# A change to a kernel

A Trainium2 kernel in raw Bass. Each change is traced through the code before it is run; then its result is given, and at the end why.

## The inputs

From the reference program:

~~~python
kernel_name = 'mk_conv_preact_d1_conv_nchw64_3bdc3f'
_drawn_inputs = setup_inputs
def setup_inputs(seed: int = 0):
    np.random.seed(seed)
    _w = jnp.asarray
    def _rec_inputs():
        import jax
        import jax.numpy as jnp
        _gk = jax.random.key(seed)
        x = -7.791e-05 + 0.5477 * jax.random.normal(jax.random.fold_in(_gk, 1), (16, 64, 256, 256), jnp.float32)
        return x
    x = _rec_inputs()
    def _L0_conv_setup():
        import jax, jax.numpy as jnp
        import numpy as np
        EPS = 0.001
        key = jax.random.key(seed)
        k1, k2 = jax.random.split(key)
        B, C, W, H = (16, 64, 256, 256)
        x = jax.random.normal(k1, (B, C, W, H), dtype=jnp.float32)
        keep = (jax.random.uniform(k2, (B, W, H)) < 0.3).astype(jnp.float32)
        x = x * keep[:, None, :, :]
        return {'x': x}
    _L0_conv_all = _L0_conv_setup()
    _L0_conv_in = {k: v for k, v in _L0_conv_all.items() if k in ()}
    del _L0_conv_all
    return {
        "x": x,
    }
def setup_inputs(seed=0):
    import zlib
    import numpy as np
    out = dict(_drawn_inputs(seed))
    spreads = {}
    factors = {}
    for name, (base, spread) in spreads.items():
        noise = np.random.default_rng([zlib.crc32(name.encode()), seed]).standard_normal(out[name].shape)
        drawn = base * np.exp(spread * noise) if base else spread * noise
        out[name] = jnp.asarray(drawn.astype(out[name].dtype))
    for name, factor in factors.items():
        out[name] = (out[name] * factor).astype(out[name].dtype)
    return out
~~~

## The kernel

This version passes the check below. Lines that stand in the diff are not repeated here, as marked.

~~~python
from contextlib import ExitStack
import concourse.bass as bass
from concourse import mybir
ALU = mybir.AluOpType
ACT = mybir.ActivationFunctionType
F32 = mybir.dt.float32
U8 = mybir.dt.uint8
I32 = mybir.dt.int32
AX_X = mybir.AxisListType.X
P = 128
GROUPS = 32
# ... lines 12 to 52 stand in the diff
            return ctx.enter_context(nc.sbuf_tensor(name, shape, dt))
        def psum(name, shape):
# ... lines 55 to 112 stand in the diff
        counted = sem("counted")
        flag_ready = sem("flag_ready")
        mask_given = sem("mask_given")
        mask_spread = sem("mask_spread")
        tile_loaded = sem("tile_loaded")
        tile_step = sem("tile_step")
# ... lines 119 to 140 stand in the diff
            for j in range(TILES):
# ... lines 142 to 181 stand in the diff
            pool.wait_ge(consts_ready, 5)
            pool.affine_select(out=unit_matrix, in_=unit_matrix, compare_op=ALU.is_equal, fill=0.0, base=0,
                               pattern=[[-1, P]], channel_multiplier=1).then_inc(consts_ready, 1)
# ... lines 185 to 233 stand in the diff
        def _(pe):
            def small(n, out_, lhsT, rhs, start=True, stop=True):
                pe.wait_ge(small_in, n)
                nc.tensor.matmul(out_, lhsT, rhs, start=start, stop=stop).then_inc(small_out, 1)
# ... lines 238 to 254 stand in the diff
                        m = u * ADDS + flushed.index(i)
# ... lines 256 to 276 stand in the diff
            V = nc.vector
            steps = [0]
            def note(ins):
                steps[0] += 1
                ins.then_inc(dve_step, 1)
                return steps[0]
# ... lines 283 to 371 stand in the diff
                if done >= 2:
# ... lines 373 to 406 stand in the diff
                link(V.reciprocal(inv_total, inv_total))
                dve.wait_ge(mask_spread, 16 * MASK_MOVES)
                def then(k, ins):
                    ins.then_inc(tile_step, 1)
                    dve.wait_ge(tile_step, k)
# ... lines 412 to 441 stand in the diff
                        tile_g(1, u, a, k + 1)
                        then(k + 2, V.tensor_scalar(tile_b, tile_a, bn_mean[:, bass.ds(u, 1)], None, ALU.subtract))
                        then(k + 3, V.tensor_tensor(tile_a, tile_b, mask[:, a, :], ALU.mult))
# ... lines 445 to 468 stand in the diff
                        tile_g(2, u, a, k + 1)
                        then(k + 2, V.tensor_scalar(tile_b, mask[:, a, :], -1.0, 1.0, ALU.mult, ALU.add))
                        dve.wait_ge(tile_stored, u * (HALVES * 16) + (a + 1) * 16)
                        then(k + 3, V.scalar_tensor_tensor(out=tile_y, in0=mask[:, a, :], scalar=all_inv[:, bass.ds(u, 1)],
                                                           in1=tile_b, op0=ALU.mult, op1=ALU.add))
                        then(k + 4, V.tensor_tensor(tile_b, tile_a, tile_y, ALU.mult))
                        then(k + 5, V.tensor_tensor(tile_y, tile_b, tile_x, ALU.add))
                        dve.sem_inc(tile_used, 1)
                        dve.sem_inc(tile_out, 1)
            dve.wait_ge(flag_ready, 1)
            any_left_out = dve.value_load(left_out[0:1, 0:1], min_val=0, max_val=B * W * H)
            with dve.If(any_left_out > 0):
                general()
            dve.nop()
def kernel(x):
    import numpy as _np
    import concourse.bacc as _bacc
    from concourse.bass_utils import run_bass_kernel_spmd as _run
    nc = _bacc.Bacc("TRN2", target_bir_lowering=False, num_devices=1)
    a = _np.ascontiguousarray(x)
    x_dram = nc.dram_tensor("in_x_dram", a.shape, mybir.dt.from_np(a.dtype), kind="ExternalInput").ap()
    out_dram = nc.dram_tensor("out_0_dram", a.shape, F32, kind="ExternalOutput").ap()
    norm_conv_kernel(nc, x_dram, out_dram)
    r = _run(nc, [{"in_x_dram": a}], core_ids=[0])
    return r.results[0]["out_0_dram"]
~~~

## The check

Each version is built for the chip and then run in the instruction-level simulator with its race detector on. The run must end, and the outputs must be finite and agree with the reference within bounds. A version can fail by a data race, a semaphore race, a deadlock, NaN or inf, wrong values, a read of memory that it has not written, or a refusal by the build. The simulator fills memory that was never written with NaN and refuses most reads of bytes that still belong to an earlier tile.

## Change 1, to the kernel above

~~~diff
--- before.py
+++ after.py
@@ -12,41 +12,37 @@
 GN_EPS = 1e-5
 BN_EPS = 1e-3
 BLK = 512
-SUB_BLOCKS = 2
-OUT_SUBS = 2
 HALVES = 2
-RING = 5
+TILE_IMAGES = 4
+RING = 10
 G_BUFS = 3
 FLUSH_BANKS = 3
 KEPT_BANKS = 4
-STORE_PARTS = 2
-STATS = 6
+TRIPLE = 3
 def norm_conv_kernel(nc: bass.Bass, x: bass.AP, out: bass.AP):
     B, C, W, H = x.shape
     UNITS = GROUPS
     UNIT_C = C // GROUPS
-    IMAGES = B // HALVES
-    Q = P // IMAGES
-    PARTS = Q // UNIT_C
-    N = W * H // PARTS
+    ROWS = P // UNIT_C
+    N = W * H // ROWS
     BLOCKS = N // BLK
-    SUB = SUB_BLOCKS * BLK
-    TILES = UNITS * HALVES
-    TILE_SUBS = N // SUB
-    UNIT_SUBS = HALVES * TILE_SUBS
-    OUT = OUT_SUBS * SUB
-    TILE_OUTS = N // OUT
-    PART = N // STORE_PARTS
-    PART_OUTS = PART // OUT
-    ROWS = P // UNIT_C
-    assert UNIT_C == 2 and SUB_BLOCKS == 2 and Q == 16 and ROWS * SUB_BLOCKS == P
-    EVERY = UNIT_SUBS // KEPT_BANKS
-    kept = [i for i in range(UNIT_SUBS) if i % EVERY == EVERY - 1]
-    flushed = [i for i in range(UNIT_SUBS) if i not in kept]
+    UNIT_TILES = B // TILE_IMAGES
+    TILES = UNITS * UNIT_TILES
+    TILE_N = TILE_IMAGES * N
+    TILE_BLOCKS = TILE_IMAGES * BLOCKS
+    UNIT_BLOCKS = B * BLOCKS
+    BLOCK_STATS = 2 * TRIPLE
+    FOLDS = 2 * BLOCKS
+    FOLD_N = BLK // 2
+    assert UNIT_C == 2 and BLOCKS == 2 and ROWS * BLOCKS == P and RING * TILE_N == 10 * 4096
+    EVERY = B // KEPT_BANKS
+    kept = [i for i in range(B) if i % EVERY == EVERY - 1]
+    flushed = [i for i in range(B) if i not in kept]
     ADDS = len(flushed)
     SMALLS = 4
-    x_rows, out_rows = (t.rearrange("b c w h -> b (c w h)").rearrange("(a i) (u q n) -> a u q i n", a=HALVES, u=UNITS, q=Q)
-                        for t in (x, out))
+    pool_images = [i for i in range(B) if i % 3 == 2]
+    act_images = [i for i in range(B) if i not in pool_images]
+    x_rows, out_rows = (t.rearrange("b c w h -> b (c w h)").rearrange("b (u p n) -> u p b n", u=UNITS, p=P) for t in (x, out))
     ctx = ExitStack()
     with ctx:
         def sb(name, shape, dt=F32):
@@ -55,58 +51,62 @@
             return ctx.enter_context(nc.psum_tensor(name, shape, F32))
         def sem(name):
             return ctx.enter_context(nc.semaphore(name))
-        slots = sb("slots", [P, RING * N])
-        g = sb("g", [P, G_BUFS, SUB])
+        slots = sb("slots", [P, RING * TILE_N])
+        g = sb("g", [P, G_BUFS, N])
         sums = sb("sums", [P, ADDS, BLK])
-        stats = sb("stats", [P, HALVES, BLOCKS * STATS])
-        mv = sb("mv", [P, HALVES, 2])
-        group_mean = sb("group_mean", [P, TILES])
-        group_rstd = sb("group_rstd", [P, TILES])
-        out_scale = sb("out_scale", [P, TILES])
-        out_bias = sb("out_bias", [P, TILES])
-        pairs = sb("pairs", [P, 9, HALVES])
-        dev, second, std, half, guess, newton, minus_mean, z, var_g = (pairs[:, i, :] for i in range(9))
-        shifted = sb("shifted", [P, HALVES])[:, :]
-        square = sb("square", [P, HALVES])[:, :]
-        col = sb("col", [P, 8])
-        z_sum, bn_std, bn_half, bn_guess, bn_newton, bn_inv, n_max, inv_total = (col[:, i:i + 1] for i in range(8))
+        stats = sb("stats", [P, 2, UNIT_BLOCKS * BLOCK_STATS])
+        group_mean = sb("group_mean", [P, UNITS * B])
+        group_rstd = sb("group_rstd", [P, UNITS * B])
+        group_bias = sb("group_bias", [P, 2, B])
+        out_scale = sb("out_scale", [P, 2, B])
+        out_bias = sb("out_bias", [P, 2, B])
+        dev = sb("dev", [P, B, FOLDS])
+        spread = sb("spread", [P, B, FOLDS])
+        by_image = sb("by_image", [P, 6, B])
+        var, std, half, guess, newton, rstd_square = (by_image[:, i, :] for i in range(6))
+        col = sb("col", [P, 11])
+        (z_sum, shifted_sum, var_sum, bn_std, bn_half, bn_guess, bn_newton, bn_inv, n_max, inv_total, bn_mean_col) = (
+            col[:, i:i + 1] for i in range(11))
         eps = sb("eps", [P, 2])
         group_avg = sb("group_avg", [P, P])
         chan_avg = sb("chan_avg", [P, P])
-        ones = sb("ones", [P, P])
         pair_sum = sb("pair_sum", [P, ROWS])
-        image_of_row = sb("image_of_row", [P, IMAGES])
-        unit_matrix = slots[:, (RING - 1) * N:(RING - 1) * N + P]
+        unit_matrix = slots[:, (RING - 1) * TILE_N:(RING - 1) * TILE_N + P]
         not_zero = sb("not_zero", [P, 2, BLK], U8)
-        n_part = sb("n_part", [P, UNIT_SUBS])
+        n_part = sb("n_part", [P, B])
         n_row = sb("n_row", [P, 1])[:, :]
         left_out = sb("left_out", [1, 1], I32)
-        tile_x, tile_a, tile_b, held, tile_y = (slots[:, i * N:(i + 1) * N] for i in range(5))
-        mask = held[:, 0:N // 2].bitcast(U8).rearrange("p (a n) -> p a n", a=HALVES)
-        mask_rows = held[:, N // 2:3 * N // 4].bitcast(U8).rearrange("p (k n) -> p k n", k=UNIT_SUBS)
-        tables = held[:, 3 * N // 4:3 * N // 4 + 6 * TILES].rearrange("p (i t) -> p i t", i=6)
-        tile_sums, first_g, first_work, with_pad, first_square, table_work = (tables[:, i, :] for i in range(6))
-        by_unit = held[:, 7 * N // 8:7 * N // 8 + 8 * UNITS].rearrange("p (i t) -> p i t", i=8)
-        total, bn_mean, bn_var, all_std, all_half, all_guess, all_newton, all_inv = (by_unit[:, i, :] for i in range(8))
-        few = held[:, 15 * N // 16:15 * N // 16 + 64]
-        n_rows, pad, has_pad, first_row = few[:, 0:2], few[:, 2:4], few[:, 4:6], few[:, 6:7]
-        n_diag = few[:, 16:16 + B].rearrange("p (a i) -> p a i", a=HALVES)
+        HALF = B // HALVES * N
+        tile_x, tile_a, tile_b, held, tile_y = (slots[:, i * HALF:(i + 1) * HALF] for i in range(5))
+        mask = held[:, 0:HALF // 2].bitcast(U8).rearrange("p (a n) -> p a n", a=HALVES)
+        mask_rows = held[:, HALF // 2:3 * HALF // 4].bitcast(U8).rearrange("p (k n) -> p k n", k=B)
+        first_g = held[:, 6144:6144 + UNITS * B]
+        first_work = held[:, 6656:6656 + UNITS * B]
+        tile_sums = held[:, 7168:7168 + UNITS * HALVES]
+        by_unit = held[:, 7232:7232 + 10 * UNITS].rearrange("p (i t) -> p i t", i=10)
+        (total, from_pad, bn_mean, bn_var, all_std, all_half, all_guess, all_newton, all_inv, both) = (
+            by_unit[:, i, :] for i in range(10))
+        few = held[:, 7680:7680 + 3 * B + 1]
+        pad, has_pad, n_image, first_row = few[:, 0:B], few[:, B:2 * B], few[:, 2 * B:3 * B], few[:, 3 * B:3 * B + 1]
         flush = [psum(f"flush{i}", [P, BLK]) for i in range(FLUSH_BANKS)]
         stay = [psum(f"stay{i}", [P, BLK]) for i in range(KEPT_BANKS)]
         small_ps = psum("small_ps", [P, BLK])
-        mean_ps, var_ps, bn_mean_ps, bn_var_ps = (small_ps[:, 0:2], small_ps[:, 2:4], small_ps[:, 4:5], small_ps[:, 5:6])
+        mean_ps, var_ps = (small_ps[:, i * B * FOLDS:(i + 1) * B * FOLDS] for i in range(2))
+        bn_mean_ps, bn_var_ps, count_ps = (small_ps[:, 128 + i:129 + i] for i in range(3))
         consts_ready = sem("consts_ready")
         matrices_ready = sem("matrices_ready")
         loaded = [sem(f"loaded{i}") for i in range(RING)]
-        stored = [[sem(f"stored{i}_{k}") for k in range(STORE_PARTS)] for i in range(RING)]
+        stored = [sem(f"stored{i}") for i in range(RING)]
         summed = sem("summed")
         dve_step = sem("dve_step")
         small_in = sem("small_in")
         small_out = sem("small_out")
+        sqrt_in = sem("sqrt_in")
         sqrt_out = sem("sqrt_out")
         rstd_ready = sem("rstd_ready")
         scale_ready = sem("scale_ready")
-        g_ready = sem("g_ready")
+        g_by_act = sem("g_by_act")
+        g_by_pool = sem("g_by_pool")
         g_summed = sem("g_summed")
         added = sem("added")
         out_ready = sem("out_ready")
@@ -119,22 +119,34 @@
         tile_used = sem("tile_used")
         tile_out = sem("tile_out")
         tile_stored = sem("tile_stored")
-        CONSTS, MATRICES = 8, 3 + Q
+        CONSTS, MATRICES = 8, 1
+        HALF_IMAGES = B // HALVES
         SUM_STEPS, SQUARE_STEPS, OUT_STEPS = 3, 4, 5
-        MASK_MOVES = UNIT_C * SUB_BLOCKS
-        def in_ring(j, first=0, n=N):
-            at = j % RING * N
-            return slots[:, at + first:at + first + n]
-        def in_dram(rows, j, first=0, n=N):
-            return rows[j % HALVES, j // HALVES, :, :, first:first + n]
-        def as_rows(v):
-            return v
+        MASK_MOVES = UNIT_C * BLOCKS
+        GENERAL_TILES = UNITS * HALVES
+        def in_ring(j):
+            at = j % RING * TILE_N
+            return slots[:, at:at + TILE_N].rearrange("p (i n) -> p i n", i=TILE_IMAGES)
+        def in_dram(rows, j):
+            i = j % UNIT_TILES * TILE_IMAGES
+            return rows[j // UNIT_TILES, :, i:i + TILE_IMAGES, :]
+        def image_in_ring(u, i):
+            return in_ring(u * UNIT_TILES + i // TILE_IMAGES)[:, i % TILE_IMAGES, :]
+        def triples(u):
+            return stats[:, u % 2, :].rearrange("p (i f t) -> p i f t", i=B, t=TRIPLE)
         def wait_for_load(engine, j):
             engine.wait_ge(loaded[j % RING], 16 * (j // RING + 1))
+        def wait_for_g(engine, u, i):
+            if i in pool_images:
+                engine.wait_ge(g_by_pool, u * len(pool_images) + pool_images.index(i) + 1)
+            else:
+                engine.wait_ge(g_by_act, u * len(act_images) + act_images.index(i) + 1)
+        def wait_for_g_buffer(engine, n):
+            if n >= G_BUFS:
+                engine.wait_ge(g_summed, (n + 1 - G_BUFS) * BLOCKS)
         def wait_for_all_stores(engine):
             for j in range(TILES - RING, TILES):
-                for k in range(STORE_PARTS):
-                    engine.wait_ge(stored[j % RING][k], 16 * (j // RING + 1))
+                engine.wait_ge(stored[j % RING], 16 * (j // RING + 1))
         block = ctx.enter_context(nc.Block())
         @block.sync
         def _(sp):
@@ -142,40 +154,39 @@
                 if j == RING - 1:
                     sp.wait_ge(matrices_ready, MATRICES)
                 if j >= RING:
-                    for k in range(STORE_PARTS):
-                        sp.wait_ge(stored[j % RING][k], 16 * (j // RING))
-                sp.dma_start(as_rows(in_ring(j)), in_dram(x_rows, j)).then_inc(loaded[j % RING], 16)
+                    sp.wait_ge(stored[j % RING], 16 * (j // RING))
+                sp.dma_start(in_ring(j), in_dram(x_rows, j)).then_inc(loaded[j % RING], 16)
             sp.wait_ge(flag_ready, 1)
             any_left_out = sp.value_load(left_out[0:1, 0:1], min_val=0, max_val=B * W * H)
             wait_for_all_stores(sp)
             with sp.If(any_left_out > 0):
                 sp.wait_ge(mask_given, 1)
                 for c in range(UNIT_C):
-                    for k in range(SUB_BLOCKS):
-                        into = mask[c * ROWS:(c + 1) * ROWS, :, :].rearrange("p a (m k n) -> p (a m) k n", k=SUB_BLOCKS, n=BLK)
-                        sp.dma_start(into[:, :, k, :],
-                                     mask_rows[k * ROWS:(k + 1) * ROWS, :, :]).then_inc(mask_spread, 16)
+                    for k in range(BLOCKS):
+                        into = mask[c * ROWS:(c + 1) * ROWS, :, :].rearrange("p a (i k n) -> p (a i) k n", k=BLOCKS, n=BLK)
+                        sp.dma_start(into[:, :, k, :], mask_rows[k * ROWS:(k + 1) * ROWS, :, :]).then_inc(mask_spread, 16)
+                def half_in_dram(rows, u, a):
+                    return rows[bass.ds(u, 1), :, a * HALF_IMAGES:(a + 1) * HALF_IMAGES, :].rearrange("o p i n -> (o p) i n")
+                def on_chip(v):
+                    return v.rearrange("p (i n) -> p i n", i=HALF_IMAGES)
                 for sweep in range(2):
                     with sp.Fori(0, UNITS) as u:
                         for a in range(HALVES):
-                            sp.wait_ge(tile_used, u * HALVES + (sweep * TILES + a + 1))
-                            sp.dma_start(as_rows(tile_x), x_rows[a, bass.ds(u, 1), :, :, :].rearrange(
-                                "o q i n -> (o q) i n")).then_inc(tile_loaded, 16)
+                            sp.wait_ge(tile_used, u * HALVES + (sweep * GENERAL_TILES + a + 1))
+                            sp.dma_start(on_chip(tile_x), half_in_dram(x_rows, u, a)).then_inc(tile_loaded, 16)
                 sp.sem_inc(tile_stored, 16)
                 with sp.Fori(0, UNITS) as u:
                     for a in range(HALVES):
-                        sp.wait_ge(tile_used, u * HALVES + (2 * TILES + a + 1))
-                        sp.dma_start(as_rows(tile_x), x_rows[a, bass.ds(u, 1), :, :, :].rearrange(
-                            "o q i n -> (o q) i n")).then_inc(tile_loaded, 16)
+                        sp.wait_ge(tile_used, u * HALVES + (2 * GENERAL_TILES + a + 1))
+                        sp.dma_start(on_chip(tile_x), half_in_dram(x_rows, u, a)).then_inc(tile_loaded, 16)
                         sp.wait_ge(tile_out, u * HALVES + (a + 1))
-                        sp.dma_start(out_rows[a, bass.ds(u, 1), :, :, :].rearrange("o q i n -> (o q) i n"),
-                                     as_rows(tile_y)).then_inc(tile_stored, 16)
-                sp.wait_ge(tile_stored, (TILES + 1) * 16)
+                        sp.dma_start(half_in_dram(out_rows, u, a), on_chip(tile_y)).then_inc(tile_stored, 16)
+                sp.wait_ge(tile_stored, (GENERAL_TILES + 1) * 16)
             sp.nop()
         @block.gpsimd
         def _(pool):
             pool.memset(unit_matrix, 1.0).then_inc(consts_ready, 1)
-            pool.memset(ones[:, :], 1.0).then_inc(consts_ready, 1)
+            pool.memset(group_avg[:, :], 1.0 / (P * FOLDS)).then_inc(consts_ready, 1)
             pool.memset(chan_avg[:, :], 0.0).then_inc(consts_ready, 1)
             pool.memset(eps[:, 0:1], GN_EPS).then_inc(consts_ready, 1)
             pool.memset(eps[:, 1:2], BN_EPS).then_inc(consts_ready, 1)
@@ -185,49 +196,56 @@
             for c in range(UNIT_C):
                 rows = slice(c * ROWS, (c + 1) * ROWS)
                 pool.wait_ge(consts_ready, 6 + c)
-                pool.memset(chan_avg[rows, rows], 1.0 / (HALVES * ROWS)).then_inc(consts_ready, 1)
+                pool.memset(chan_avg[rows, rows], 1.0 / (ROWS * B * FOLDS)).then_inc(consts_ready, 1)
             pool.wait_ge(consts_ready, CONSTS)
             for u in range(UNITS):
                 pool.wait_ge(rstd_ready, u + 1)
-                for i in range(UNIT_SUBS):
-                    n = u * UNIT_SUBS + i
-                    j = u * HALVES + i // TILE_SUBS
-                    if n >= G_BUFS:
-                        pool.wait_ge(g_summed, (n + 1 - G_BUFS) * SUB_BLOCKS)
-                    pool.tensor_scalar(g[:, n % G_BUFS, :], in_ring(j, i % TILE_SUBS * SUB, SUB),
-                                       group_mean[:, j:j + 1], group_rstd[:, j:j + 1],
-                                       ALU.subtract, ALU.mult).then_inc(g_ready, 1)
+                for i in pool_images:
+                    n = u * B + i
+                    wait_for_g_buffer(pool, n)
+                    pool.tensor_scalar(g[:, n % G_BUFS, :], image_in_ring(u, i), group_mean[:, n:n + 1],
+                                       group_rstd[:, n:n + 1], ALU.subtract, ALU.mult).then_inc(g_by_pool, 1)
             pool.nop()
         @block.scalar
         def _(act):
             act.wait_ge(consts_ready, CONSTS)
             nc.scalar.activation(bn_std, eps[:, 0:1], ACT.Sqrt).then_inc(sqrt_out, 1)
-            def square_roots(u):
-                act.wait_ge(small_out, u * SMALLS + 2)
-                nc.scalar.activation(std, var_ps, ACT.Sqrt, bias=eps[:, 0:1]).then_inc(sqrt_out, 1)
+            def normalise(u, i):
+                n = u * B + i
+                wait_for_g_buffer(act, n)
+                nc.scalar.activation(g[:, n % G_BUFS, :], image_in_ring(u, i), ACT.Identity,
+                                     bias=group_bias[:, u % 2, i:i + 1], scale=group_rstd[:, n:n + 1]).then_inc(g_by_act, 1)
+            def put_out(u, i):
+                wait_for_g(act, u, i)
+                v = image_in_ring(u, i)
+                nc.scalar.activation(v, v, ACT.Identity, bias=out_bias[:, u % 2, i:i + 1],
+                                     scale=out_scale[:, u % 2, i:i + 1]).then_inc(out_ready, 1)
+            def store(u, t):
+                j = u * UNIT_TILES + t
+                act.wait_ge(out_ready, (j + 1) * TILE_IMAGES)
+                act.dma_start(in_dram(out_rows, j), in_ring(j)).then_inc(stored[j % RING], 16)
+            for u in range(UNITS):
+                act.wait_ge(sqrt_in, 2 * u + 1)
+                nc.scalar.activation(std, var, ACT.Sqrt, bias=eps[:, 0:1]).then_inc(sqrt_out, 1)
+                act.wait_ge(rstd_ready, u + 1)
+                normalise(u, 0)
+                normalise(u, 1)
                 act.wait_ge(small_out, u * SMALLS + 4)
                 nc.scalar.activation(bn_std, bn_var_ps, ACT.Sqrt, bias=eps[:, 1:2]).then_inc(sqrt_out, 1)
-            def put_out(u):
                 act.wait_ge(scale_ready, (u + 1) * 2)
-                for a in range(HALVES):
-                    j = u * HALVES + a
-                    for k in range(TILE_OUTS):
-                        act.wait_ge(g_ready, j * TILE_SUBS + (k + 1) * OUT_SUBS)
-                        piece = in_ring(j, k * OUT, OUT)
-                        nc.scalar.activation(piece, piece, ACT.Identity, bias=out_bias[:, j:j + 1],
-                                             scale=out_scale[:, j:j + 1]).then_inc(out_ready, 1)
-                        if (k + 1) % PART_OUTS == 0:
-                            part = k // PART_OUTS
-                            act.wait_ge(out_ready, j * TILE_OUTS + k + 1)
-                            act.dma_start(in_dram(out_rows, j, part * PART, PART),
-                                          as_rows(in_ring(j, part * PART, PART))).then_inc(stored[j % RING][part], 16)
-            for u in range(UNITS):
-                square_roots(u)
-                put_out(u)
+                put_out(u, 0)
+                for i in range(2, B):
+                    if i in act_images:
+                        normalise(u, i)
+                    if (i - 1) % TILE_IMAGES == 0 and i > TILE_IMAGES:
+                        store(u, (i - 1) // TILE_IMAGES - 1)
+                    put_out(u, i - 1)
+                put_out(u, B - 1)
+                store(u, UNIT_TILES - 1)
             act.wait_ge(flag_ready, 1)
             any_left_out = act.value_load(left_out[0:1, 0:1], min_val=0, max_val=B * W * H)
             with act.If(any_left_out > 0):
-                act.wait_ge(small_in, UNITS * SMALLS + 6)
+                act.wait_ge(sqrt_in, 2 * UNITS + 1)
                 nc.scalar.activation(all_std, bn_var, ACT.Sqrt).then_inc(sqrt_out, 1)
             act.nop()
         @block.tensor
@@ -238,17 +256,16 @@
             pe.wait_ge(consts_ready, CONSTS)
             pe.wait_ge(matrices_ready, MATRICES)
             def statistics(u):
-                small(u * SMALLS + 1, mean_ps, group_avg[:, :], mv[:, :, 0])
-                small(u * SMALLS + 2, var_ps, group_avg[:, :], second)
+                small(u * SMALLS + 1, mean_ps, group_avg[:, :], triples(u)[:, :, :, 1])
+                small(u * SMALLS + 2, var_ps, group_avg[:, :], spread[:, :, :])
                 small(u * SMALLS + 3, bn_mean_ps, chan_avg[:, :], z_sum)
                 pe.wait_ge(small_in, u * SMALLS + 4)
-                for a in range(HALVES):
-                    last = nc.tensor.matmul(bn_var_ps, chan_avg[:, :], square[:, a:a + 1], start=a == 0, stop=a == 1)
-                last.then_inc(small_out, 1)
+                nc.tensor.matmul(bn_var_ps, chan_avg[:, :], var_sum, start=True, stop=False)
+                nc.tensor.matmul(bn_var_ps, chan_avg[:, :], shifted_sum, start=False, stop=True).then_inc(small_out, 1)
             def channel_sums(u):
-                for i in range(UNIT_SUBS):
-                    n = u * UNIT_SUBS + i
-                    pe.wait_ge(g_ready, n + 1)
+                for i in range(B):
+                    n = u * B + i
+                    wait_for_g(pe, u, i)
                     if i in kept:
                         bank, first, final = stay[kept.index(i)], u == 0, u == UNITS - 1
                     else:
@@ -256,21 +273,20 @@
                         bank, first, final = flush[m % FLUSH_BANKS], True, True
                         if m >= FLUSH_BANKS:
                             pe.wait_ge(added, m + 1 - FLUSH_BANKS)
-                    for k in range(SUB_BLOCKS):
+                    for k in range(BLOCKS):
                         nc.tensor.matmul(bank[k * ROWS:(k + 1) * ROWS, :], pair_sum[:, :],
                                          g[:, n % G_BUFS, k * BLK:(k + 1) * BLK],
                                          start=first, stop=final).then_inc(g_summed, 1)
             for u in range(UNITS):
                 statistics(u)
                 channel_sums(u)
-            small(UNITS * SMALLS + 1, small_ps[:, 8:9], ones[:, :], n_row)
+            small(UNITS * SMALLS + 1, count_ps, group_avg[:, :], n_row)
             pe.wait_ge(flag_ready, 1)
             any_left_out = pe.value_load(left_out[0:1, 0:1], min_val=0, max_val=B * W * H)
             with pe.If(any_left_out > 0):
-                small(UNITS * SMALLS + 2, small_ps[:, 0:HALVES], group_avg[:, :], n_rows)
-                small(UNITS * SMALLS + 3, small_ps[:, 16:16 + B], ones[:, :], few[:, 16:16 + B])
-                small(UNITS * SMALLS + 4, small_ps[:, 64:64 + UNITS], chan_avg[:, :], total)
-                small(UNITS * SMALLS + 5, small_ps[:, 128:128 + UNITS], chan_avg[:, :], total)
+                small(UNITS * SMALLS + 2, small_ps[:, 0:B], group_avg[:, :], n_part[:, :])
+                small(UNITS * SMALLS + 3, small_ps[:, 64:64 + UNITS], chan_avg[:, :], total)
+                small(UNITS * SMALLS + 4, small_ps[:, 128:128 + UNITS], chan_avg[:, :], total)
             pe.nop()
         @block.vector
         def _(dve):
@@ -283,89 +299,92 @@
             def link(ins):
                 note(ins)
                 dve.wait_ge(dve_step, steps[0])
+            def product_with_sum(out_, a, b, total_, scale=1.0):
+                return V.scalar_tensor_tensor(out=out_, in0=a, scalar=scale, in1=b, op0=ALU.mult, op1=ALU.mult, accum_out=total_)
+            def over_folds(v):
+                return v.unsqueeze(2).to_broadcast([P, B, FOLDS])
             dve.wait_ge(consts_ready, CONSTS)
             V.tensor_tensor(pair_sum[:, :], unit_matrix[:, 0:ROWS], unit_matrix[:, ROWS:P], ALU.add).then_inc(matrices_ready, 1)
-            V.tensor_reduce(image_of_row[:, :], unit_matrix.rearrange("p (q i) -> p i q", q=Q), AX_X,
-                            ALU.add).then_inc(matrices_ready, 1)
-            dve.wait_ge(matrices_ready, 2)
-            for q in range(Q):
-                V.tensor_scalar(group_avg[:, q * IMAGES:(q + 1) * IMAGES], image_of_row[:, :], 1.0 / Q, None,
-                                ALU.mult).then_inc(matrices_ready, 1)
-            dve.sem_inc(matrices_ready, 1)
-            def block_stats(j, k):
-                if k == 0:
+            def block_stats(u, k):
+                j = u * UNIT_TILES + k // TILE_BLOCKS
+                if k % TILE_BLOCKS == 0:
                     wait_for_load(dve, j)
-                last = V.bn_stats(stats[:, j % HALVES, k * STATS:(k + 1) * STATS], in_ring(j, k * BLK, BLK))
-                if k == BLOCKS - 1:
+                source = in_ring(j).rearrange("p i n -> p (i n)")[:, k % TILE_BLOCKS * BLK:(k % TILE_BLOCKS + 1) * BLK]
+                last = V.bn_stats(stats[:, u % 2, k * BLOCK_STATS:(k + 1) * BLOCK_STATS], source)
+                if k == UNIT_BLOCKS - 1:
                     last.then_inc(summed, 1)
             def add_sums(u, i):
                 at = flushed.index(i)
                 m = u * ADDS + at
-                dve.wait_ge(g_summed, (u * UNIT_SUBS + i + 1) * SUB_BLOCKS)
+                dve.wait_ge(g_summed, (u * B + i + 1) * BLOCKS)
                 if u == 0:
                     V.tensor_copy(sums[:, at, :], flush[m % FLUSH_BANKS][:, :]).then_inc(added, 1)
                 else:
                     dve.wait_ge(added, m + 1 - ADDS)
                     V.tensor_tensor(sums[:, at, :], flush[m % FLUSH_BANKS][:, :], sums[:, at, :], ALU.add).then_inc(added, 1)
-            def statistics(u):
-                at = slice(u * HALVES, (u + 1) * HALVES)
-                mean, var, rstd = mv[:, :, 0], mv[:, :, 1], group_rstd[:, at]
-                dve.wait_ge(summed, (u + 1) * HALVES)
-                note(V.bn_aggr(mv[:, 0, :], stats[:, 0, :]))
-                V.bn_aggr(mv[:, 1, :], stats[:, 1, :]).then_inc(small_in, 1)
-                dve.wait_ge(dve_step, steps[0])
-                dve.wait_ge(small_in, u * SMALLS + 1)
+            def statistics(u, meanwhile):
+                at = slice(u * B, (u + 1) * B)
+                mean, rstd, bias = group_mean[:, at], group_rstd[:, at], group_bias[:, u % 2, :]
+                means, squares = triples(u)[:, :, :, 1], triples(u)[:, :, :, 2]
+                dve.wait_ge(summed, u + 1)
+                dve.sem_inc(small_in, 1)
+                meanwhile(1)
                 dve.wait_ge(small_out, u * SMALLS + 1)
-                had_dev = note(V.tensor_tensor(dev, mean, mean_ps, ALU.subtract))
-                note(V.tensor_copy(group_mean[:, at], mean_ps))
-                note(V.tensor_scalar(minus_mean, mean_ps, -1.0, None, ALU.mult))
-                dve.wait_ge(dve_step, had_dev)
-                for a in range(HALVES):
-                    ins = V.tensor_scalar(second[:, a:a + 1], dev[:, a:a + 1], dev[:, a:a + 1], mv[:, a, 1:2], ALU.mult, ALU.add)
-                    note(ins) if a == 0 else ins.then_inc(small_in, 1)
+                link(V.tensor_reduce(mean, mean_ps.rearrange("p (i f) -> p i f", f=FOLDS), AX_X, ALU.add))
+                link(V.tensor_tensor(dev[:, :, :], means, over_folds(mean), ALU.subtract))
+                link(V.tensor_tensor(spread[:, :, :], dev[:, :, :], dev[:, :, :], ALU.mult))
+                V.scalar_tensor_tensor(out=spread[:, :, :], in0=squares, scalar=1.0 / FOLD_N, in1=spread[:, :, :],
+                                       op0=ALU.mult, op1=ALU.add).then_inc(small_in, 1)
+                meanwhile(1)
+                dve.wait_ge(small_out, u * SMALLS + 2)
+                V.tensor_reduce(var, var_ps.rearrange("p (i f) -> p i f", f=FOLDS), AX_X, ALU.add).then_inc(sqrt_in, 1)
+                dve.wait_ge(sqrt_in, 2 * u + 1)
+                had_half = note(V.tensor_scalar(half, var, GN_EPS, -0.5, ALU.add, ALU.mult))
+                meanwhile(1)
                 dve.wait_ge(sqrt_out, 2 * u + 2)
-                note(V.reciprocal(guess, std))
-                link(V.tensor_scalar(half, var_ps, GN_EPS, -0.5, ALU.add, ALU.mult))
-                for a in range(HALVES):
-                    last = note(V.tensor_scalar(newton[:, a:a + 1], half[:, a:a + 1], guess[:, a:a + 1], guess[:, a:a + 1],
-                                                ALU.mult, ALU.mult))
-                dve.wait_ge(dve_step, last)
-                for a in range(HALVES):
-                    last = note(V.tensor_scalar(rstd[:, a:a + 1], newton[:, a:a + 1], 1.5, guess[:, a:a + 1], ALU.add, ALU.mult))
-                dve.wait_ge(dve_step, last)
-                dve.sem_inc(rstd_ready, 1)
-                V.scalar_tensor_tensor(out=z, in0=dev, scalar=1.0, in1=rstd, op0=ALU.mult, op1=ALU.mult,
-                                       accum_out=z_sum).then_inc(small_in, 1)
-                for a in range(HALVES):
-                    note(V.tensor_scalar(var_g[:, a:a + 1], mv[:, a, 1:2], rstd[:, a:a + 1], rstd[:, a:a + 1], ALU.mult, ALU.mult))
-                last = note(V.tensor_tensor(minus_mean, minus_mean, rstd, ALU.mult))
+                link(V.reciprocal(guess, std))
+                link(V.tensor_tensor(newton, guess, guess, ALU.mult))
+                dve.wait_ge(dve_step, had_half)
+                link(V.tensor_tensor(newton, newton, half, ALU.mult))
+                link(V.scalar_tensor_tensor(out=rstd, in0=newton, scalar=1.5, in1=guess, op0=ALU.add, op1=ALU.mult))
+                product_with_sum(dev[:, :, :], dev[:, :, :], over_folds(rstd), z_sum).then_inc(small_in, 1)
+                V.scalar_tensor_tensor(out=bias, in0=mean, scalar=-1.0, in1=rstd, op0=ALU.mult,
+                                       op1=ALU.mult).then_inc(rstd_ready, 1)
+                link(V.tensor_tensor(rstd_square, rstd, rstd, ALU.mult))
+                link(product_with_sum(spread[:, :, :], squares, over_folds(rstd_square), var_sum, 1.0 / FOLD_N))
+                meanwhile(1)
                 dve.wait_ge(small_in, u * SMALLS + 3)
                 dve.wait_ge(small_out, u * SMALLS + 3)
-                link(V.tensor_scalar(shifted, z, bn_mean_ps, None, ALU.subtract))
-                for a in range(HALVES):
-                    ins = V.tensor_scalar(square[:, a:a + 1], shifted[:, a:a + 1], shifted[:, a:a + 1], var_g[:, a:a + 1],
-                                          ALU.mult, ALU.add)
-                    note(ins) if a == 0 else ins.then_inc(small_in, 1)
+                link(V.tensor_scalar(dev[:, :, :], dev[:, :, :], bn_mean_ps, None, ALU.subtract))
+                product_with_sum(spread[:, :, :], dev[:, :, :], dev[:, :, :], shifted_sum).then_inc(small_in, 1)
+                meanwhile(2)
                 dve.wait_ge(sqrt_out, 2 * u + 3)
                 note(V.reciprocal(bn_guess, bn_std))
                 link(V.tensor_scalar(bn_half, bn_var_ps, BN_EPS, -0.5, ALU.add, ALU.mult))
                 link(V.tensor_scalar(bn_newton, bn_half, bn_guess, bn_guess, ALU.mult, ALU.mult))
+                dve.wait_ge(rstd_ready, u + 1)
                 link(V.tensor_scalar(bn_inv, bn_newton, 1.5, bn_guess, ALU.add, ALU.mult))
-                V.tensor_scalar(out_scale[:, at], rstd, bn_inv, 1.0, ALU.mult, ALU.add).then_inc(scale_ready, 1)
-                V.tensor_scalar(out_bias[:, at], minus_mean, bn_inv, None, ALU.mult).then_inc(scale_ready, 1)
-            FIRST_ADD = BLOCKS - ADDS
+                V.tensor_scalar(out_scale[:, u % 2, :], rstd, bn_inv, 1.0, ALU.mult, ALU.add).then_inc(scale_ready, 1)
+                V.tensor_scalar(out_bias[:, u % 2, :], bias, bn_inv, None, ALU.mult).then_inc(scale_ready, 1)
+            AHEAD = 6
+            LAG = UNIT_BLOCKS - 2 * ADDS
             for u in range(UNITS):
-                for k in range(BLOCKS):
-                    block_stats(u * HALVES, k)
-                    if u and k >= FIRST_ADD:
-                        add_sums(u - 1, flushed[k - FIRST_ADD])
-                for k in range(BLOCKS):
-                    block_stats(u * HALVES + 1, k)
-                statistics(u)
+                for k in range(AHEAD if u else 0, UNIT_BLOCKS):
+                    block_stats(u, k)
+                    if u and k >= LAG and k % 2:
+                        add_sums(u - 1, flushed[(k - LAG) // 2])
+                ahead = [0]
+                def meanwhile(n):
+                    if u + 1 < UNITS:
+                        for k in range(ahead[0], ahead[0] + n):
+                            block_stats(u + 1, k)
+                    ahead[0] += n
+                statistics(u, meanwhile)
+                assert ahead[0] == AHEAD
             def count(i, done):
                 if i in kept:
                     source = stay[kept.index(i)][:, :]
-                    dve.wait_ge(g_summed, ((UNITS - 1) * UNIT_SUBS + i + 1) * SUB_BLOCKS)
+                    dve.wait_ge(g_summed, ((UNITS - 1) * B + i + 1) * BLOCKS)
                 else:
                     source = sums[:, flushed.index(i), :]
                     dve.wait_ge(added, (UNITS - 1) * ADDS + flushed.index(i) + 1)
@@ -373,34 +392,31 @@
                     dve.wait_ge(counted, done - 1)
                 V.tensor_scalar(not_zero[:, done % 2, :], source, 0.0, 0.0, ALU.not_equal, ALU.add,
                                 accum_out=n_part[:, i:i + 1]).then_inc(counted, 1)
-            for i in range(UNIT_SUBS):
+            for i in range(B):
                 if i in flushed:
                     add_sums(UNITS - 1, i)
                 if i:
                     count(i - 1, i - 1)
-            count(UNIT_SUBS - 1, UNIT_SUBS - 1)
-            dve.wait_ge(counted, UNIT_SUBS)
+            count(B - 1, B - 1)
+            dve.wait_ge(counted, B)
             V.tensor_reduce(n_row, n_part[:, :], AX_X, ALU.add).then_inc(small_in, 1)
             dve.wait_ge(small_out, UNITS * SMALLS + 1)
-            V.tensor_scalar(left_out[0:1, 0:1], small_ps[0:1, 8:9], -1.0, float(B * W * H),
+            V.tensor_scalar(left_out[0:1, 0:1], count_ps[0:1, :], -float(P * FOLDS), float(B * W * H),
                             ALU.mult, ALU.add).then_inc(flag_ready, 1)
             def general():
                 wait_for_all_stores(dve)
-                for i in range(UNIT_SUBS):
+                for i in range(B):
                     source = stay[kept.index(i)][:, :] if i in kept else sums[:, flushed.index(i), :]
                     link(V.tensor_scalar(mask_rows[:, i, :], source, 0.0, None, ALU.not_equal))
                 dve.sem_inc(mask_given, 1)
                 link(V.memset(first_row, 0.0))
                 for c in range(UNIT_C):
-                    link(V.memset(first_row[c * ROWS:c * ROWS + IMAGES, :], 1.0))
-                link(V.tensor_reduce(n_rows, n_part[:, :].rearrange("p (a m) -> p a m", a=HALVES), AX_X, ALU.add))
+                    link(V.memset(first_row[c * ROWS:c * ROWS + 1, :], 1.0))
                 dve.sem_inc(small_in, 1)
-                for a in range(HALVES):
-                    link(V.tensor_scalar(n_diag[:, a, :], image_of_row[:, :], n_rows[:, a:a + 1], None, ALU.mult))
-                dve.sem_inc(small_in, 1)
-                dve.wait_ge(small_out, UNITS * SMALLS + 3)
-                link(V.tensor_reduce(n_max, small_ps[:, 16:16 + B], AX_X, ALU.max))
-                link(V.tensor_scalar(pad, small_ps[:, 0:HALVES], -float(Q), n_max, ALU.mult, ALU.add))
+                dve.wait_ge(small_out, UNITS * SMALLS + 2)
+                link(V.tensor_scalar(n_image, small_ps[:, 0:B], float(P * FOLDS), None, ALU.mult))
+                link(V.tensor_reduce(n_max, n_image, AX_X, ALU.max))
+                link(V.tensor_scalar(pad, n_image, -1.0, n_max, ALU.mult, ALU.add))
                 link(V.tensor_scalar(has_pad, pad, 0.0, first_row, ALU.is_gt, ALU.mult))
                 link(V.tensor_scalar(pad, pad, first_row, None, ALU.mult))
                 link(V.tensor_scalar(inv_total, n_max, float(B), 1.0, ALU.mult, ALU.max))
@@ -412,30 +428,37 @@
                 def column(table, u, a):
                     return table[:, bass.ds(u * HALVES + a, 1)]
                 def tile_g(sweep, u, a, k):
-                    dve.wait_ge(tile_loaded, u * (HALVES * 16) + (sweep * TILES + a + 1) * 16)
-                    then(k, V.tensor_scalar(tile_a, tile_x, column(group_mean, u, a), column(group_rstd, u, a),
-                                            ALU.subtract, ALU.mult))
+                    dve.wait_ge(tile_loaded, u * (HALVES * 16) + (sweep * GENERAL_TILES + a + 1) * 16)
+                    for i in range(HALF_IMAGES):
+                        at = bass.ds(u * B + (a * HALF_IMAGES + i), 1)
+                        last = V.tensor_scalar(tile_a[:, i * N:(i + 1) * N], tile_x[:, i * N:(i + 1) * N], group_mean[:, at],
+                                               group_rstd[:, at], ALU.subtract, ALU.mult)
+                    then(k, last)
+                def images_of(v):
+                    return v.rearrange("p (u i) -> p u i", i=B)
+                def over_units(v):
+                    return v.unsqueeze(1).to_broadcast([P, UNITS, B])
                 def over_batch(first):
-                    for a in range(HALVES):
-                        halves = (t.rearrange("p (u a) -> p u a", a=HALVES)[:, :, a] for t in (with_pad, first, tile_sums))
-                        to, f, s = halves
-                        link(V.scalar_tensor_tensor(out=to, in0=f, scalar=pad[:, a:a + 1], in1=s, op0=ALU.mult, op1=ALU.add))
-                    both = with_pad.rearrange("p (u a) -> p u a", a=HALVES)
-                    link(V.tensor_tensor(total, both[:, :, 0], both[:, :, 1], ALU.add))
+                    link(V.tensor_tensor(images_of(first_work), images_of(first), over_units(pad), ALU.mult))
+                    link(V.tensor_reduce(from_pad, images_of(first_work), AX_X, ALU.add))
+                    halves = tile_sums.rearrange("p (u a) -> p u a", a=HALVES)
+                    link(V.tensor_tensor(both, halves[:, :, 0], halves[:, :, 1], ALU.add))
+                    link(V.tensor_tensor(total, both, from_pad, ALU.add))
                     dve.sem_inc(small_in, 1)
                 dve.sem_inc(tile_used, 1)
                 with dve.Fori(0, UNITS) as u:
                     for a in range(HALVES):
                         k = u * (HALVES * SUM_STEPS) + a * SUM_STEPS
                         tile_g(0, u, a, k + 1)
-                        then(k + 2, V.tensor_copy(column(first_g, u, a), tile_a[:, 0:1]))
+                        then(k + 2, V.tensor_copy(first_g[:, bass.ds(u * B + a * HALF_IMAGES, HALF_IMAGES)],
+                                                  tile_a.rearrange("p (i n) -> p i n", n=N)[:, :, 0]))
                         then(k + 3, V.scalar_tensor_tensor(out=tile_b, in0=tile_a, scalar=1.0, in1=mask[:, a, :], op0=ALU.mult,
                                                            op1=ALU.mult, accum_out=column(tile_sums, u, a)))
                         dve.sem_inc(tile_used, 1)
                 over_batch(first_g)
-                dve.wait_ge(small_out, UNITS * SMALLS + 4)
-                link(V.tensor_scalar(bn_mean, small_ps[:, 64:64 + UNITS], float(HALVES * ROWS), inv_total, ALU.mult, ALU.mult))
-                BEFORE = TILES * SUM_STEPS
+                dve.wait_ge(small_out, UNITS * SMALLS + 3)
+                link(V.tensor_scalar(bn_mean, small_ps[:, 64:64 + UNITS], float(ROWS * B * FOLDS), inv_total, ALU.mult, ALU.mult))
+                BEFORE = GENERAL_TILES * SUM_STEPS
                 with dve.Fori(0, UNITS) as u:
                     for a in range(HALVES):
                         k = u * (HALVES * SQUARE_STEPS) + (a * SQUARE_STEPS + BEFORE)
@@ -445,24 +468,23 @@
                         then(k + 4, V.scalar_tensor_tensor(out=tile_b, in0=tile_a, scalar=1.0, in1=tile_a, op0=ALU.mult,
                                                            op1=ALU.mult, accum_out=column(tile_sums, u, a)))
                         dve.sem_inc(tile_used, 1)
-                for a in range(HALVES):
-                    f, w = (t.rearrange("p (u a) -> p u a", a=HALVES)[:, :, a] for t in (first_g, first_work))
-                    link(V.tensor_tensor(w, f, bn_mean, ALU.subtract))
-                link(V.tensor_tensor(first_square, first_work, first_work, ALU.mult))
-                over_batch(first_square)
-                dve.wait_ge(small_out, UNITS * SMALLS + 5)
-                link(V.tensor_scalar(bn_var, small_ps[:, 128:128 + UNITS], float(HALVES * ROWS), inv_total, ALU.mult, ALU.mult))
+                link(V.tensor_tensor(images_of(first_g), images_of(first_g), bn_mean.unsqueeze(2).to_broadcast([P, UNITS, B]),
+                                     ALU.subtract))
+                link(V.tensor_tensor(first_g, first_g, first_g, ALU.mult))
+                over_batch(first_g)
+                dve.wait_ge(small_out, UNITS * SMALLS + 4)
+                link(V.tensor_scalar(bn_var, small_ps[:, 128:128 + UNITS], float(ROWS * B * FOLDS), inv_total, ALU.mult, ALU.mult))
                 link(V.tensor_scalar(bn_var, bn_var, BN_EPS, None, ALU.add))
-                dve.sem_inc(small_in, 1)
+                dve.sem_inc(sqrt_in, 1)
                 dve.wait_ge(sqrt_out, 2 * UNITS + 2)
                 link(V.reciprocal(all_guess, all_std))
                 link(V.tensor_tensor(all_newton, all_guess, all_guess, ALU.mult))
                 link(V.tensor_tensor(all_newton, all_newton, bn_var, ALU.mult))
                 link(V.tensor_scalar(all_newton, all_newton, -0.5, 1.5, ALU.mult, ALU.add))
                 link(V.tensor_tensor(all_inv, all_newton, all_guess, ALU.mult))
-                for a in range(HALVES):
-                    link(V.tensor_tensor(mask[:, a, 0:1], mask[:, a, 0:1], has_pad[:, a:a + 1], ALU.max))
-                BEFORE += TILES * SQUARE_STEPS
+                firsts = mask.rearrange("p a (i n) -> p (a i) n", n=N)[:, :, 0]
+                link(V.tensor_tensor(firsts, firsts, has_pad, ALU.max))
+                BEFORE += GENERAL_TILES * SQUARE_STEPS
                 with dve.Fori(0, UNITS) as u:
                     for a in range(HALVES):
                         k = u * (HALVES * OUT_STEPS) + (a * OUT_STEPS + BEFORE)
~~~

### Trace

1. The diff, hunk by hunk.
 - Constants: B=16, UNITS=32, ROWS=64, N=1024, BLOCKS=2, UNIT_TILES=4, TILES=128, TILE_N=4096, UNIT_BLOCKS=32, FOLDS=4, FOLD_N=256, ADDS=12, kept = {3,7,11,15}.
 - Buffers: `slots` is re-cut into 10 slots; `stats`, `group_mean`, `dev`, `spread`, `by_image` and `col` are new or resized; `ones`, `mv` and `image_of_row` go. `small_ps` columns move. New semaphores are `sqrt_in`, `g_by_act`, `g_by_pool` and a flat `stored`.
 - Helpers and sync queue: `in_ring`, `in_dram`, `wait_for_g`, `wait_for_g_buffer`, the load loop, and the general path's moves.
 - Pool: matrix constants, and g for images 2,5,8,11,14.
 - Scalar: g for the other images, square roots behind `sqrt_in`, in-place outputs, stores.
 - Tensor: statistics on folds, `channel_sums` per image.
 - Vector: `block_stats` up to 6 blocks ahead, new `statistics(u, meanwhile)`, count and general path.

2. Space. `slots` takes 163840 bytes per partition, `g` 12288, `sums` 24576, `stats` 1536, the two group tables 4096, the three [P,2,B] tables 384, `dev` and `spread` 512, `by_image` 384, `col` 44, `eps` 8, the two [P,P] matrices 1024, `pair_sum` 256, `not_zero` 1024, `n_part` 64, the two small ones 8. The sum is 210044 bytes. The Trainium skill gives about 208 KiB usable after the DMA scratch. It fits with about 2,800 bytes over, enough for small padding. PSUM uses 3+4+1 = 8 banks, the full count.

3. Ring. Can a load overwrite live data? `sp.wait_ge(stored[j % RING], 16 * (j // RING))` for j=10 asks stored[0] >= 16, the store of tile 0. That store waits `out_ready >= (j+1)*4`, four in-place outputs. Each output waits `wait_for_g`, so Pool's or Scalar's own read of the image is complete, and `rstd_ready` orders it after `bn_stats`. Tile 9 covers `unit_matrix`, and its load waits `matrices_ready >= 1`, the increment on the `pair_sum` instruction that reads it. Closed.

4. The g buffers. For n=3, `g_summed >= (3+1-3)*2 = 2` is met by both matmuls of n=0. Tensor runs images in order and waits the right producer: image 2 asks `g_by_pool >= 1`, image 3 asks `g_by_act >= 3` (act images 0,1,3). Scalar issues images 0 and 1 before its `small_out` wait, and needs Tensor only from image 3 on, when Tensor is in `channel_sums`. Closed.

5. Flush banks. In unit 0, image 4 has m=3 and waits `added >= 1`. That comes from `add_sums(0, 0)`, issued on Vector in unit 1's loop at k=9 (LAG = 32-24 = 8, odd k), before `statistics(1)`. The odd k from 9 to 31 give 12 adds, indices 0 to 11. Unit 1's tiles 4..7 have free slots, so Vector reaches those adds. Closed.

6. Statistics values. Is fold scaling consistent? `group_avg` holds 1/(128*4); the matmul on column 1 of the triples gives [P,64], and the reduction over 4 folds gives the image mean. The second pass uses M2/256 + dev². `bn_var_ps` opens with start=True on `var_sum` and adds `shifted_sum` next, with no matmul between, so the PSUM zero-region rule the Trainium skill states is kept. Consistent.

7. Stats parity. `meanwhile` in unit u writes `stats[(u+1)%2]`, last read in unit u-1 by Tensor, which Vector awaited through `small_out`, and by Vector itself earlier. Advances are 1+1+1+1+2 = 6 = AHEAD, and blocks 0..5 lie in the tile whose load is awaited at k=0. Closed.

8. Square-root counters. Scalar, per unit: `act.wait_ge(sqrt_in, 2 * u + 1)`, then the `std` activation. Vector, per unit: `V.tensor_reduce(var, ...).then_inc(sqrt_in, 1)` followed by `dve.wait_ge(sqrt_in, 2 * u + 1)`. `sqrt_out` is fine: 1 at the start and two per unit, matching 2u+2 and 2u+3. Does `sqrt_in` also get two per unit? `statistics` is printed whole. Its increments are: `small_in` by `dve.sem_inc`, `small_in` on the `spread` instruction, `sqrt_in` on the `var` reduction, `small_in` on `z_sum`, `rstd_ready` on the bias, `small_in` on `shifted_sum`, and two `scale_ready`. `note` increments only `dve_step`. The second root of a unit waits `small_out >= 4u+4` and raises `sqrt_out`, not `sqrt_in`.

9. The other `sqrt_in` increment is `dve.sem_inc(sqrt_in, 1)` inside `general()`, after all units. So one increment per unit feeds waits that step by two.
 - u=0: the value becomes 1 and both waits ask 1. They pass.
 - u=1: the reduction makes it 2; Vector asks 3 and stops there, and Scalar asks 3 and stops there.
 - u=16 would have 17 against 33; u=31 would have 32 against 63.

10. Can anything free unit 1? Vector holds the only remaining incrementers, and they are behind its own wait. Scalar never gives `sqrt_out` 4. Tensor, after the second statistics matmul of unit 1, waits `small_in >= 7`, which Vector has not raised. Pool waits `rstd_ready >= 2`. Sync waits for stores that are never issued beyond unit 0. No engine moves.

11. Does unit 0 fail earlier? `rstd` and `newton` are linked; `dev` is reused after `small_in >= 3`, the increment of its writer; `var` is awaited through `sqrt_in >= 1` before `half`. The bias is awaited by `rstd_ready` before `out_bias`. Vector's `bn_half` read of `bn_var_ps` follows `sqrt_out >= 3`, so Scalar's read of that bank is over. No earlier fault appears. New operands are SBUF or PSUM on engines able to reach them, and Pool touches only SBUF.

12. Forecast: the `sqrt_in` count stalls every schedule at unit 1 and is certain. The general path is not reached. The kernel should hang with Vector and Scalar waiting for 3 on a semaphore that stands at 2.

Verdict before the run: it deadlocks (chance of passing: 3 in 100).

### Result

The version deadlocked.

~~~text
DeadlockException: Deadlock detected!
simulate(): machine quiescent with 22 timeline(s) still parked — deadlock:
  Core 0: DVE waits for an instruction of its own.
  The program has branches, so an instruction said to be still to come may never run.
  Core 0: DVE is stuck at I-5369 (TensorScalarPtr, kernel.py:342): sqrt_in (Sem126) is 2 and must be >= 3. DVE I-5485 (TensorReduce, kernel.py:340) would add 1, but comes 81 instructions after this wait, on the same engine; 30 more instructions would add to it.
  Core 0: PE is stuck at I-3050 (Matmult, kernel.py:255): small_in (Sem124) 
~~~

## Trying a fix

Steps 8 and 9 found this: DVE I-5369 is unit 1's `dve.wait_ge(sqrt_in, 2 * u + 1)`, with `sqrt_in` at 2 against 3. All three `sqrt_in` waits, the last one in Scalar's general path, must count one increment per unit.

~~~diff
--- before.py
+++ after.py
@@ -226,5 +226,5 @@
                 act.dma_start(in_dram(out_rows, j), in_ring(j)).then_inc(stored[j % RING], 16)
             for u in range(UNITS):
-                act.wait_ge(sqrt_in, 2 * u + 1)
+                act.wait_ge(sqrt_in, u + 1)
                 nc.scalar.activation(std, var, ACT.Sqrt, bias=eps[:, 0:1]).then_inc(sqrt_out, 1)
                 act.wait_ge(rstd_ready, u + 1)
@@ -246,5 +246,5 @@
             any_left_out = act.value_load(left_out[0:1, 0:1], min_val=0, max_val=B * W * H)
             with act.If(any_left_out > 0):
-                act.wait_ge(sqrt_in, 2 * UNITS + 1)
+                act.wait_ge(sqrt_in, UNITS + 1)
                 nc.scalar.activation(all_std, bn_var, ACT.Sqrt).then_inc(sqrt_out, 1)
             act.nop()
@@ -339,5 +339,5 @@
                 dve.wait_ge(small_out, u * SMALLS + 2)
                 V.tensor_reduce(var, var_ps.rearrange("p (i f) -> p i f", f=FOLDS), AX_X, ALU.add).then_inc(sqrt_in, 1)
-                dve.wait_ge(sqrt_in, 2 * u + 1)
+                dve.wait_ge(sqrt_in, u + 1)
                 had_half = note(V.tensor_scalar(half, var, GN_EPS, -0.5, ALU.add, ALU.mult))
                 meanwhile(1)
~~~

The reduction of unit u raises `sqrt_in` to u+1, which both waits now ask; the general path's increment makes 33, the new final threshold. The next reduction follows Vector's `sqrt_out` waits, so `var` is not overwritten early. `sqrt_out` still rises twice per unit. No space changes. The risk is a fault in later units, such as a reused ring slot or parity buffer, that the stall at unit 1 hid; the traced counts close there. Chance of passing: 88 in 100.

The patched version passed the check.

The run confirms that no later unit stalls or races in the simulator; the patched version was not run on a chip. The patch cures the fault, adds no order and gives up no overlap. The cause's "must count one increment per unit" is too strong: the old thresholds would also be met by raising `sqrt_in` a second time in each unit. The result does not show whether the run entered the general path, so the edit there rests on the count alone: 32 increments from the units and one in `general()` make the 33 that it asks.

## Why change 1 failed

The rule comes from the code's arithmetic: a counted wait passes only if the increments that do not lie behind it reach its threshold.

The starting kernel had no `sqrt_in`: Scalar waited on `small_out, u * SMALLS + 2`, which did rise by `SMALLS` per unit.

A chip would hang too; the Trainium skill's page "Debugging Trainium Hangs" lists unsatisfiable semaphore waits as a kernel-level cause.

The trace in hindsight. The trace's forecast was right, and steps 8 and 9 decided it.

One claim is false. Step 4 says Scalar "needs Tensor only from image 3 on"; that is so for unit 0's buffer waits only. In unit 1, image 0 has n=16 and already waits `g_summed` >= (16+1-3)*2 = 28. Those increments come from unit 0's `channel_sums`, so the step's finding stands.

Step 10's Tensor wait agrees with the message's stuck Matmult on `small_in`. The patched version settles the doubts on ring and flush banks as far as the simulator checks them.

To carry over. When a change adds a counted wait in a loop, or changes its semaphore, its threshold or its increments, count the increments per trip and compare them with the step of every wait threshold, at the second trip and at the total used after the loop. A threshold such as `2 * u + 1` is met on trip 0 even when only one increment per trip exists.
